# A change to a kernel

A Trainium2 kernel in raw Bass. Each change is traced through the code before it is run; then its result is given, and at the end why.

## The inputs

From the reference program:

~~~python
kernel_name = 'mk_sandwich_d1_jaxref_r8_02bf34'
~~~

The reference program's inputs, by name, type and shape:

~~~text
L0_attn_x: float32 [16, 256, 128]
L0_attn_W_in: float32 [128, 512]
L0_attn_b_in: float32 [512]
L0_attn_conv_w: float32 [256, 1, 4]
L0_attn_conv_b: float32 [256]
L0_attn_W_xp: float32 [256, 32]
L0_attn_b_xp: float32 [32]
L0_attn_W_dt: float32 [256, 256]
L0_attn_b_dt: float32 [256]
L0_attn_A_log: float32 [256, 16]
L0_attn_D_skip: float32 [256]
L0_attn_W_out: float32 [256, 128]
L0_attn_b_out: float32 [128]
L0_attn_alpha: float32 [128]
L0_attn_beta: float32 [128]
L0_ffn_weight: float32 [128, 128]
L0_ffn_bias: float32 [128]
~~~

## The kernel

This version passes the check below. Parts that the changes do not touch are left out, as marked.

~~~python
from contextlib import ExitStack
import concourse.bass as bass
from concourse import mybir
F32 = mybir.dt.float32
BF16 = mybir.dt.bfloat16
I32 = mybir.dt.int32
ALU = mybir.AluOpType
ACT = mybir.ActivationFunctionType
AX_X = mybir.AxisListType.X
P = 128
DM = 128
DI = 256
HALVES = DI // P
DS = 16
TAPS = 4
L = 256
BATCH = 16
PAIR = 2
PAIRS = BATCH // PAIR
TC = L // P
CH = PAIR * TC
TOK = PAIR * L
SG = 2
UNITS = (DS // SG) * PAIR
# ... lines 25 to 38 stand in the diff
STD_EPS = 1e-6
FP8_MAX = 448.0
EXP_BITS = 0x7F800000
# ... lines 42 to 56 stand in the diff
    def __init__(self, value, least=None):
        self.v = value
        self.least = value if least is None else least
    def plus(self, k):
        return Pair(self.v + k, self.least + k)
    def after(self, d):
        if isinstance(self.v, int):
            return self.v >= d
        assert self.least >= d
        return True
def nth(pair, per, k):
    return pair.v * per + k
def trailing(pair, par, n, lag, per=UNITS):
    if n >= lag:
        return pair, par, n - lag
    if not pair.after(1):
        return None
# ... lines 74 to 81 stand in the diff
                   W_out, b_out, alpha, beta, ffn_w, ffn_b, out):
    ctx = ExitStack()
    with ctx:
        def sb(name, shape, dt=F32):
            return ctx.enter_context(nc.sbuf_tensor(name, shape, dt))
        def ps(name, shape):
            return ctx.enter_context(nc.psum_tensor(name, shape, F32))
        def sem(name):
            return ctx.enter_context(nc.semaphore(name))
        x_all = sb("x_all", [P, (PAIRS + 1) * CH * DM])
        h2T = sb("h2T", [DM, PAIRS * TOK])
        w_in = sb("w_in", [P, 2 * DI])
        w_dt = sb("w_dt", [P, HALVES, DI])
        w_xp = sb("w_xp", [P, HALVES, 2 * DS])
        w_out = sb("w_out", [P, HALVES, DM])
        w_ffn = sb("w_ffn", [P, DM])
        w_ffnT = sb("w_ffnT", [P, DM])
        bin_c = sb("bin_c", [P, 2 * HALVES])
        cw = sb("cw", [P, HALVES, TAPS])
        w_tap = sb("w_tap", [P, TAPS, DI])
# ... lines 102 to 104 left out
        edge = sb("edge", [P, HALVES, PAIR, TAPS - 1])
# ... lines 106 to 112 left out
        bout_r = sb("bout_r", [P, DM])
        alpha_r = sb("alpha_r", [P, DM])
        beta_r = sb("beta_r", [P, DM])
        fb_r = sb("fb_r", [P, DM])
# ... lines 117 to 124 left out
        xn = sb("xn", [P, 2, CH * DM])
        xnb = sb("xnb", [P, 2, CH * DM])
        xnT = sb("xnT", [DM, PAIR, TAPS - 1 + L])
        pre = sb("pre", [P, HALVES, TOK])
        xc = sb("xc", [P, 2, HALVES, TOK])
        sz = sb("sz", [P, 2, HALVES, TOK])
        dt_v = sb("dt_v", [P, HALVES, TOK])
        dt_e = sb("dt_e", [P, HALVES, TOK])
        delta = sb("delta", [P, 2, HALVES, PAIR, L])
        u = sb("u", [P, HALVES, TOK])
        uT = sb("uT", [P, 2, CH, DI])
        Bt = sb("Bt", [P, 2, DS // SG, PAIR, TC, SG])
        Ct = sb("Ct", [P, 2, CH, DS])
        decay = sb("decay", [P, DECAYS, HALVES, PAIR, SG, L])
# ... lines 139 to 149 stand in the diff
        bmv = sb("bmv", [P, CH, 2])
        bvar = sb("bvar", [P, CH])
        bstd = sb("bstd", [P, CH])
        bstd2 = sb("bstd2", [P, CH])
        bscale = sb("bscale", [P, CH])
        bshift = sb("bshift", [P, CH])
        h2 = sb("h2", [P, CH * DM])
        amax_p = sb("amax_p", [P, PAIRS])
# ... lines 158 to 161 left out
        wq_m = sb("wq_m", [P, 3, DM])
        wqT = sb("wqT", [P, DM], BF16)
        x_top = sb("x_top", [1, 1])
        x_scale = sb("x_scale", [P, 8])
        wqT_g = sb("wqT_g", [P, DM], BF16)
        bias_g = sb("bias_g", [P, DM])
        ones_row = sb("ones_row", [1, P])
        xq = sb("xq", [P, 2, TOK], BF16)
        fst = sb("fst", [P, CH, 6])
        fmv = sb("fmv", [P, 2, CH, 2])
        flog = sb("flog", [P, CH])
        frstd = sb("frstd", [P, 2, CH])
# ... lines 174 to 183 stand in the diff
        bbank = ps("bbank", [P, BANK])
        dve_waited = sem("dve_waited")
        pool_waited = sem("pool_waited")
        x_first = sem("x_first")
        x_second = sem("x_second")
# ... lines 189 to 228 left out
        bc_ready = sem("bc_ready")
        uT_ready = sem("uT_ready")
        decay_ready = sem("decay_ready")
        diag_ready = sem("diag_ready")
        drive_ready = sem("drive_ready")
# ... lines 234 to 240 stand in the diff
        y_ready = sem("y_ready")
        gated = sem("gated")
        res_ready = sem("res_ready")
        b_step = sem("b_step")
        b_var = sem("b_var")
        b_root = sem("b_root")
        b_sum = sem("b_sum")
# ... lines 248 to 268 left out
        xq_ready = sem("xq_ready")
        f_full = sem("f_full")
        f_stats = sem("f_stats")
        f_mv = sem("f_mv")
        f_log = sem("f_log")
# ... lines 274 to 280 stand in the diff
        x_k = x_all[:, :].rearrange("p (k d) -> p k d", d=DM)
        XS_STEPS = 10
        B_STEPS = 8
        block = ctx.enter_context(nc.Block())
        first_banks = [drive[:, 0, 0, :], drive[:, 0, 1, :], drive[:, 1, 0, :], drive[:, 1, 1, :],
                       fbank[:, :], bbank[:, :], hT[:, 0, :], drive[:, 0, 0, :], drive[:, 0, 1, :]]
        def is_first(pr):
            return isinstance(pr.v, int) and pr.v == 0
        def is_last(pr):
            return isinstance(pr.v, int) and pr.v == PAIRS - 1
# ... lines 291 to 294 left out
        def back_bank(pr, k):
            if is_last(pr):
                return (bbank[:, :], fbank[:, :], drive[:, 0, 0, :], drive[:, 0, 1, :])[k]
            return bbank[:, :]
        def x_bank(early):
            return hT[:, 1, :] if early else fbank[:, :]
        def f_bank(g):
            return drive[:, g // 2 % 2, g % 2, :]
        def other(grp, par, d):
            q = grp.plus(d)
            if isinstance(q.v, int) and not 0 <= q.v < PAIRS:
# ... lines 306 to 310 left out
        def chunks(t):
            return t.rearrange("p (j d) -> p j d", d=DM)
# ... lines 313 to 319 left out
        def _(sp):
            slow = dict(allow_slow_non_contiguous=True)
            sp.dma_start(x_k[:, 0:CH, :], x_v[:, 0:CH, :]).then_inc(x_first, 16)
            sp.dma_start(w_ffn[:, :], ffn_w).then_inc(wf_loaded, 16)
            sp.dma_start(w_in[:, :], W_in).then_inc(w_in_loaded, 16)
            sp.dma_start(cw_r[:, :, :], conv_w.rearrange("(o d) a k -> o d (a k)", o=1).to_broadcast([P, DI, TAPS])).then_inc(tap_loaded, 16)
            sp.dma_start(cw[:, :, :], conv_w.rearrange("(h p) a k -> p h (a k)", p=P)).then_inc(conv_loaded, 16)
            sp.dma_start(bin_c[:, :], column(b_in), **slow).then_inc(conv_loaded, 16)
            sp.dma_start(cb[:, :], column(conv_b), **slow).then_inc(conv_loaded, 16)
            sp.dma_start(x_k[:, CH:2 * CH, :], x_v[:, CH:2 * CH, :]).then_inc(x_second, 16)
            sp.dma_start(w_dt[:, :, :], W_dt.rearrange("(h p) n -> p h n", p=P)).then_inc(wm_loaded, 16)
            sp.dma_start(bdt[:, :], column(b_dt), **slow).then_inc(wm_loaded, 16)
            sp.dma_start(w_xp[:, :, :], W_xp.rearrange("(h p) n -> p h n", p=P)).then_inc(wm_loaded, 16)
            sp.dma_start(bxp_r[:, :], row(b_xp)).then_inc(wm_loaded, 16)
            sp.dma_start(a_log[:, :, :], A_log.rearrange("(h p) n -> p h n", p=P)).then_inc(wm_loaded, 16)
            sp.dma_start(x_k[:, 2 * CH:PAIRS * CH, :], x_v[:, 2 * CH:, :]).then_inc(x_rest, 16)
            sp.dma_start(dskip[:, :], column(D_skip), **slow).then_inc(wr_loaded, 16)
            sp.dma_start(w_out[:, :, :], W_out.rearrange("(h p) n -> p h n", p=P)).then_inc(wr_loaded, 16)
            sp.dma_start(bout_r[:, :], row(b_out)).then_inc(wr_loaded, 16)
            sp.dma_start(alpha_r[:, :], row(alpha)).then_inc(wr_loaded, 16)
            sp.dma_start(beta_r[:, :], row(beta)).then_inc(wr_loaded, 16)
# ... lines 341 to 349 stand in the diff
        def _(pool):
            pool.memset(ident[:, :], 0.0).then_inc(ident_zero, 1)
            pool.memset(minus_half[:, :], -0.5).then_inc(consts_ready, 1)
            pool.memset(half[:, :], 0.5).then_inc(consts_ready, 1)
            pool.memset(ones_row[:, :], 1.0).then_inc(consts_ready, 1)
            pool.memset(x_all[:, PAIRS * TOK:], 0.0).then_inc(consts_ready, 1)
            pool.wait_ge(ident_zero, 1)
# ... lines 357 to 359 left out
            def front_root(pr):
                pool.wait_ge(ln1_var, nth(pr, 1, 1))
                if pr.after(1):
                    pool.wait_ge(xn_ready, nth(pr, 1, 0))
                nc.gpsimd.tensor_tensor(rstd1[:, :], var1[:, :], minus_half[:, :], ALU.pow).then_inc(ln1_rstd, 1)
            def front_residual(pr, par):
                pool.wait_ge(xn_ready, nth(pr, 1, 1))
                if pr.after(2):
                    pool.wait_ge(res_ready, nth(pr.plus(-1), 1, 0))
                if not pr.after(1):
                    pool.wait_ge(wr_loaded, 16 * 6)
                nc.gpsimd.tensor_tensor(chunks(xnb[:, par, :]), chunks(xn[:, par, :]), on_chunks(bout_r[:, :]), ALU.add)\
                    .then_inc(xnb_ready, 1)
            def front_u(pr, par):
                pool.wait_ge(delta_ready, nth(pr, 1, 1))
                d = delta[:, par, :, :, :].rearrange("p h b t -> p h (b t)")
                nc.gpsimd.tensor_tensor(u[:, :, :], d, xc[:, par, :, :], ALU.mult).then_inc(u_ready, 1)
            def diag_b(pr, par, n):
                g, b = n // PAIR, n % PAIR
                if n == 0:
                    pool.wait_ge(bc_ready, nth(pr, 3, 2))
                old = trailing(pr, par, n, DIAGS)
                if old:
                    pool.wait_ge(drive_ready, nth(old[0], 2 * UNITS, 2 * old[2] + 2))
                pool.sem_inc(pool_waited, 1)
                b_cols = Bt[:, par, g, b, :, :].rearrange("p c s -> p (c s)").unsqueeze(2).to_broadcast([P, TC * SG, P])
                nc.gpsimd.affine_select(out=diag[:, n % DIAGS, :, :, :].rearrange("p c s t -> p (c s) t"), in_=b_cols,
                                        compare_op=ALU.is_equal, fill=0.0, base=0, pattern=[[0, TC * SG], [-1, P]],
                                        channel_multiplier=1).then_inc(diag_ready, 1)
            def add_terms(pr, par, n):
                g, b = n // PAIR, n % PAIR
# ... lines 391 to 414 stand in the diff
                    .then_inc(b_affine, 1)
                pool.wait_ge(b_affine, nth(pr, 2, 1))
                nc.gpsimd.tensor_tensor(chunks(nrm[:, :]), chunks(nrm[:, :]), on_chunks(beta_r[:, :]), ALU.add)\
                    .then_inc(b_affine, 1)
            def back_sum(pr):
                pool.wait_ge(b_normed, nth(pr, 2, 2))
                x1 = x_all[:, bass.ds(pr.v * TOK, TOK)]
                nc.gpsimd.tensor_tensor(x1, x1, nrm[:, :], ALU.add).then_inc(b_sum, 1)
            def back_root(pr, k):
# ... lines 424 to 426 left out
            def steps_at(pr, par, at, front, back):
                nxt, npar, prv, ppar = pr.plus(1), 1 - par, pr.plus(-1), 1 - par
                if front:
                    for _ in due(POOL_STEPS, "front_root", at):
                        front_root(pr.plus(2))
                    for _ in due(POOL_STEPS, "front_residual", at):
                        front_residual(nxt, npar)
                    for _ in due(POOL_STEPS, "front_u", at):
                        front_u(nxt, npar)
                if back:
                    for _ in due(POOL_STEPS, "sum_states", at):
                        sum_states(prv, ppar)
                    for _ in due(POOL_STEPS, "back_gate", at):
# ... lines 440 to 446 left out
            def slot(pr, par, front, back, units=UNITS):
                for n in range(units):
# ... lines 449 to 453 left out
                    old = trailing(pr, par, n, LAG_A)
# ... lines 455 to 459 left out
            nc.gpsimd.tensor_scalar(b_minus[:, :], bin_c[:, 0:HALVES], -1.0, None, ALU.mult).then_inc(edge_step, 1)
            nc.gpsimd.tensor_copy(cw_upto[:, 0, :], cw[:, :, 0]).then_inc(edge_step, 1)
            for tap in range(1, TAPS):
                pool.wait_ge(edge_step, 1 + tap)
                nc.gpsimd.tensor_tensor(cw_upto[:, tap, :], cw_upto[:, tap - 1, :], cw[:, :, tap], ALU.add).then_inc(edge_step, 1)
            for first in range(TAPS - 1):
                nc.gpsimd.tensor_tensor(edge[:, :, :, first],
                                        cw_upto[:, TAPS - 2 - first, :].unsqueeze(2).to_broadcast([P, HALVES, PAIR]),
                                        b_minus[:, :].unsqueeze(2).to_broadcast([P, HALVES, PAIR]), ALU.mult)\
                    .then_inc(edge_ready, 1)
            pool.wait_ge(edge_step, 1 + TAPS)
            nc.gpsimd.tensor_tensor(in_bias[:, :], cw_upto[:, TAPS - 1, :], bin_c[:, 0:HALVES], ALU.mult).then_inc(edge_ready, 1)
            pool.wait_ge(edge_ready, TAPS)
            nc.gpsimd.tensor_tensor(in_bias[:, :], in_bias[:, :], cb[:, :], ALU.add).then_inc(edge_ready, 1)
            front_root(Pair(1))
            for n in range(LEAD):
                diag_b(Pair(0), 0, n)
            front_residual(Pair(0), 0)
            slot(Pair(0), 0, True, False)
            with pool.Fori(0, (PAIRS - 2) // 2) as i:
                for k in range(2):
                    slot(Pair(i * 2 + (1 + k), 1 + k), 1 - k, True, True)
            slot(Pair(PAIRS - 1), 1, False, True)
            slot(Pair(PAIRS), 0, False, False, LAG_A)
            for k in range(3):
                back_root(Pair(PAIRS - 1), k)
            def round_up(grp, par):
# ... lines 487 to 504 stand in the diff
            def front_xnT(pr, early=False):
                act.wait_ge(xnT_full, nth(pr, 1, 1))
                nc.scalar.activation(xnT[:, :, TAPS - 1:], x_bank(early).rearrange("p (b t) -> p b t", b=PAIR), ACT.Copy)\
                    .then_inc(xnT_ready, 1)
            def normalize(dst, src, shift, scale):
                for j in range(CH):
                    last = nc.scalar.activation(dst(j), src(j), ACT.Identity, bias=shift[:, j:j + 1], scale=scale[:, j:j + 1])
                return last
            def part(t):
                return lambda j: t[:, DM * j:DM * j + DM]
            def tokens(pr):
                return lambda j: x_all[:, bass.ds(pr.v * TOK + DM * j, DM)]
            def front_norm(pr, par):
                act.wait_ge(ln1_shift, nth(pr, 1, 1))
                if pr.after(2):
                    act.wait_ge(xnb_ready, nth(pr.plus(-1), 1, 0))
                normalize(part(xn[:, par, :]), tokens(pr), shift1, rstd1).then_inc(xn_ready, 1)
            def back_norms(pr, k):
# ... lines 523 to 529 left out
            def front_xin(pr, h):
# ... lines 531 to 541 left out
            def front_silu_z(pr, par, h):
                act.wait_ge(front_full, nth(pr, 9, 3 + h))
                if pr.after(2):
                    act.wait_ge(gated, nth(pr.plus(-2), 1, 1))
# ... lines 546 to 551 left out
            def front_dt(pr, m):
# ... lines 553 to 555 left out
            def front_exp(pr):
                act.wait_ge(dt_low, nth(pr, 1, 1))
                nc.scalar.activation(dt_e[:, :, :], dt_e[:, :, :], ACT.Exp).then_inc(sp_exp, 1)
            def front_log(pr):
                act.wait_ge(sp_exp, nth(pr, 1, 1))
                nc.scalar.activation(dt_e[:, :, :], dt_e[:, :, :], ACT.Ln, bias=1.0).then_inc(sp_log, 1)
            def front_uT(pr, par, k):
                act.wait_ge(front_full, nth(pr, 9, 8 + k))
                nc.scalar.activation(uT[:, par, 2 * k:2 * k + 2, :],
                                     front_bank(pr, 7 + k).rearrange("p (j d) -> p j d", d=DI), ACT.Copy)\
                    .then_inc(uT_ready, 1)
            def exp_decay(pr, par, m):
# ... lines 568 to 570 left out
                old = trailing(pr, par, PAIR * g + 1, PAIR * DECAYS)
                if old:
                    act.wait_ge(scan_done, nth(old[0], 2 * UNITS, 2 * old[2] + h + 1))
                for s in range(SG):
                    last = nc.scalar.activation(decay[:, g % DECAYS, h, :, s, 1:], delta[:, par, h, :, 1:],
                                                ACT.Exp, scale=a_neg[:, h, SG * g + s:SG * g + s + 1])
                last.then_inc(decay_ready, 1)
            def scale_c(pr, par, n, c):
                g, b = n // PAIR, n % PAIR
# ... lines 580 to 594 stand in the diff
                act.wait_ge(back_full, nth(pr, 4, 4))
                nc.scalar.activation(h2T[:, bass.ds(pr.v * TOK, TOK)], back_bank(pr, 3), ACT.Copy).then_inc(h2T_ready, 1)
            def steps_at(pr, par, at, front, back):
                nxt, npar, prv = pr.plus(1), 1 - par, pr.plus(-1)
                if front:
                    for _ in due(ACT_STEPS, "front_norm", at):
                        front_norm(pr.plus(2), par)
                    for k in due(ACT_STEPS, "front_xin", at):
                        front_xin(nxt, k)
                    for _ in due(ACT_STEPS, "silu_table", at):
                        load_table(SILU_TABLE)
                    for k in due(ACT_STEPS, "front_silu", at):
# ... lines 607 to 610 left out
                    for _ in due(ACT_STEPS, "exp_table", at):
                        load_table(EXP_LN_TABLE)
                    for _ in due(ACT_STEPS, "front_xnT", at):
                        front_xnT(pr.plus(2))
                    for m in due(ACT_STEPS, "front_dt", at):
                        front_dt(nxt, m)
                    for _ in due(ACT_STEPS, "front_exp", at):
                        front_exp(nxt)
                    for _ in due(ACT_STEPS, "front_log", at):
# ... lines 620 to 627 left out
            def slot(pr, par, front, back, units=UNITS):
                for n in range(units):
# ... lines 630 to 636 left out
                    old = trailing(pr, par, n, LAG_C)
# ... lines 638 to 655 left out
            act.sem_inc(xc_ready, 1)
# ... lines 657 to 667 left out
            front_uT(Pair(0), 0, 0)
            for m in range(1, max(HALVES, DECAY_LEAD)):
                exp_decay(Pair(0), 0, m)
            front_xnT(Pair(1), early=True)
            slot(Pair(0), 0, True, False)
            with act.Fori(0, (PAIRS - 2) // 2) as i:
                for k in range(2):
                    slot(Pair(i * 2 + (1 + k), 1 + k), 1 - k, True, True)
            slot(Pair(PAIRS - 1), 1, False, True)
            slot(Pair(PAIRS), 0, False, False, LAG_C)
            for k in range(3):
                back_norms(Pair(PAIRS - 1), k)
            def scale_x(grp, par):
                act.wait_ge(h2T_ready, nth(grp, 1, 1))
                if grp.after(2):
                    act.wait_ge(r_ready, grp.v - 1)
                nc.scalar.activation(tq[:, par, :], h2T[:, bass.ds(grp.v * TOK, TOK)], ACT.Copy,
# ... lines 685 to 694 stand in the diff
                last.then_inc(f_norm, 1)
            def last_root(grp, par):
                if grp.v == 0:
                    act.wait_ge(xs_step, XS_STEPS)
                act.wait_ge(f_mv, nth(grp, 1, 1))
# ... lines 700 to 702 left out
            def tail(grp, par):
                old, new = other(grp, par, -2), other(grp, par, 2)
                if old:
                    last_root(*old)
                if new:
                    scale_x(*new)
                if old:
                    last_norm(*old)
            act.wait_ge(xs_step, 3)
            in_turn(tail, range(-2, PAIRS + 2))
        @block.tensor
        def _(pe):
# ... lines 715 to 723 left out
            def front_transpose(pr, par, free=None, early=False):
# ... lines 725 to 727 left out
                for j in range(CH):
                    last = nc.tensor.transpose(x_bank(early)[:, P * j:P * j + P], xn[:, par, DM * j:DM * j + DM], ident[:, :])
                last.then_inc(xnT_full, 1)
            def front_in(pr, k):
# ... lines 732 to 747 left out
            def front_dt(pr, par, m):
# ... lines 749 to 753 left out
                for h in range(HALVES):
                    last = nc.tensor.matmul(front_bank(pr, 4 + m), w_dt[:, h, P * m:P * m + P], xc[:, par, h, :],
                                            start=(h == 0), stop=(h == HALVES - 1))
                last.then_inc(front_full, 1)
            def front_bc(pr, par):
                bank_free(front_read, pr, 6)
                for j in range(CH):
                    for h in range(HALVES):
                        last = nc.tensor.matmul(front_bank(pr, 6)[:, 2 * DS * j:2 * DS * (j + 1)], xc[:, par, h, P * j:P * j + P],
                                                w_xp[:, h, :], start=(h == 0), stop=(h == HALVES - 1))
                last.then_inc(front_full, 1)
            def front_ut(pr, k):
# ... lines 766 to 772 left out
                for jj in range(2):
                    j = 2 * k + jj
                    for h in range(HALVES):
                        last = nc.tensor.transpose(dst[:, DI * jj + P * h:DI * jj + P * h + P],
                                                   u[:, h, P * j:P * j + P], ident[:, :])
                last.then_inc(front_full, 1)
            def drive_unit(pr, par, n):
# ... lines 780 to 783 left out
                old = trailing(pr, par, n, 2)
                for h in range(HALVES):
                    if old:
                        pe.wait_ge(scan_done, nth(old[0], 2 * UNITS, 2 * old[2] + h + 1))
                    dst = drive[:, n % 2, h, :].rearrange("p (s t) -> p s t", s=SG)
                    for c in range(TC):
                        last = nc.tensor.matmul(dst[:, :, P * c:P * c + P], uT[:, par, TC * b + c, P * h:P * h + P],
                                                diag[:, n % DIAGS, c, :, :], start=True, stop=True)
                    last.then_inc(drive_ready, 1)
            def transpose_states(pr, par, n, c):
                if c == 0:
                    pe.wait_ge(scan_done, nth(pr, 2 * UNITS, 2 * n + 2))
                old = trailing(pr, par, n, 1)
                if old:
                    if old[2] // PAIR in DIRECT:
                        pe.wait_ge(direct_done, nth(old[0], DIRECTS, directs(turn(DIRECT, old[2]), SG - 1, c)))
                    else:
                        pe.wait_ge(term_ready, nth(old[0], TC * SCALED_N, TC * turn(SCALED_G, old[2]) + c + 1))
                for s in range(SG):
                    for h in range(HALVES):
                        last = nc.tensor.transpose(hT[:, c, DI * s + P * h:DI * s + P * h + P],
                                                   state[:, n % STATES, h, s, P * c:P * c + P], ident[:, :])
                last.then_inc(hT_ready, 1)
            def back_y(pr, h):
                if h == 0:
                    pe.wait_ge(ysum_ready, nth(pr, 2, 2))
                bank_free(back_read, pr, h)
                for j in range(CH):
                    last = nc.tensor.transpose(back_bank(pr, h)[:, P * j:P * j + P], ysumT[:, j, P * h:P * h + P], ident[:, :])
                last.then_inc(back_full, 1)
            def back_out(pr):
                pe.wait_ge(gated, nth(pr, 1, 1))
# ... lines 816 to 822 stand in the diff
                pe.wait_ge(h2_ready, nth(pr, 1, 1))
                bank_free(back_read, pr, 3)
                if uT_next:
                    pe.wait_ge(uT_ready, nth(pr.plus(2), 2, 2))
                for j in range(CH):
                    last = nc.tensor.transpose(back_bank(pr, 3)[:, P * j:P * j + P], h2[:, DM * j:DM * j + DM], ident[:, :])
                last.then_inc(back_full, 1)
            def steps_at(pr, par, at, front, back):
                nxt, npar, prv = pr.plus(1), 1 - par, pr.plus(-1)
                if front:
                    for k in due(PE_STEPS, "front_in", at):
                        front_in(nxt, k)
                    for _ in due(PE_STEPS, "front_transpose", at):
                        front_transpose(pr.plus(2), par, (sz_ready, nth(nxt, 2, 2)))
                    for m in due(PE_STEPS, "front_dt", at):
                        front_dt(nxt, npar, m)
                    for _ in due(PE_STEPS, "front_bc", at):
                        front_bc(nxt, npar)
                    for k in due(PE_STEPS, "front_ut", at):
                        front_ut(nxt, k)
                if back:
                    for h in due(PE_STEPS, "back_y", at):
                        back_y(prv, h)
                    for _ in due(PE_STEPS, "back_out", at):
                        back_out(prv)
                    for _ in due(PE_STEPS, "back_transpose", at):
                        back_transpose(prv, front)
            def slot(pr, par, front, back, units=UNITS):
                for n in range(units):
# ... lines 852 to 854 left out
                    old = trailing(pr, par, n, LAG_T)
# ... lines 856 to 883 left out
            for h in range(HALVES):
                pe.wait_ge(xin_ready, 1 + h)
                for m in range(HALVES):
                    last = nc.tensor.matmul(front_bank(Pair(0), 4 + m), w_dt[:, h, P * m:P * m + P], xc[:, 0, h, :],
                                            start=(h == 0), stop=(h == HALVES - 1))
                    if h == HALVES - 1:
                        last.then_inc(front_full, 1)
# ... lines 891 to 894 left out
            for h in range(HALVES):
                pe.wait_ge((half_u, u_ready)[h], 1)
                for k in range(2):
                    for jj in range(2):
                        j = 2 * k + jj
                        last = nc.tensor.transpose(front_bank(Pair(0), 7 + k)[:, DI * jj + P * h:DI * jj + P * h + P],
                                                   u[:, h, P * j:P * j + P], ident[:, :])
                    if h == HALVES - 1:
                        last.then_inc(front_full, 1)
# ... lines 904 to 909 left out
            last_pair = Pair(PAIRS - 1)
            keep_warm(drive[:, 1, 1, :], 28)
            pe.wait_ge(h2T_ready, PAIRS - 1)
# ... lines 913 to 919 left out
            def tail(grp, par):
# ... lines 921 to 927 left out
                for j in range(CH):
                    last = nc.tensor.matmul(f_bank(grp.v)[:, DM * j:DM * j + DM], xq[:, par, P * j:P * j + P],
                                            wqT_g[:, :], start=False, stop=(j == CH - 1))
                last.then_inc(f_full, 1)
            in_turn(tail, range(PAIRS))
        @block.vector
        def _(dve):
            def front_stats(pr):
                for j in range(CH):
                    nc.vector.bn_stats(st[:, j, :], x_all[:, bass.ds(pr.v * TOK + DM * j, DM)]).then_inc(ln1_stats, 1)
                dve.wait_ge(ln1_stats, nth(pr, CH, CH))
                dve.sem_inc(dve_waited, 1)
# ... lines 940 to 942 left out
                nc.vector.tensor_scalar(var1[:, :], mv[:, :, 1], LN_EPS, None, ALU.add).then_inc(ln1_var, 1)
            def front_shift(pr):
                dve.wait_ge(ln1_rstd, nth(pr, 1, 1))
                nc.vector.scalar_tensor_tensor(out=shift1[:, :], in0=mv[:, :, 0], scalar=-1.0, in1=rstd1[:, :],
                                               op0=ALU.mult, op1=ALU.mult).then_inc(ln1_shift, 1)
            def front_low(pr):
# ... lines 949 to 951 left out
            def front_bc(pr, par):
# ... lines 953 to 959 left out
                nc.vector.tensor_tensor(Ct[:, par, :, :], bc[:, :, :, DS:].rearrange("p b c n -> p (b c) n"),
                                        on_chunks(bxp_r[:, DS:]), ALU.add).then_inc(bc_ready, 1)
            def front_delta(pr, par):
# ... lines 963 to 965 left out
            def scan_half(pr, par, n, h):
                g, b = n // PAIR, n % PAIR
                old = trailing(pr, par, n, STATES)
                if old and h == 0:
                    dve.wait_ge(hT_ready, nth(old[0], 2 * UNITS, 2 * old[2] + 2))
# ... lines 971 to 973 left out
                nc.vector.tensor_tensor_scan(state[:, n % STATES, h, :, :].rearrange("p s t -> p (s t)"),
                                             decay[:, g % DECAYS, h, b, :, :].rearrange("p s t -> p (s t)"),
                                             drive[:, n % 2, h, :], 0.0, ALU.mult, ALU.add).then_inc(scan_done, 1)
            def add_direct(pr, par, n):
                g, b = n // PAIR, n % PAIR
                if g not in DIRECT:
                    return
                j = turn(DIRECT, n)
                if j == 0 and pr.after(1):
                    dve.wait_ge(ysum_ready, nth(pr.plus(-1), PAIR, 0))
                for s in range(SG):
                    for c in range(TC):
                        a = acc_d[:, par, b, c, :]
                        src = hT[:, c, DI * s:DI * s + DI]
                        by = Ct[:, par, TC * b + c, SG * g + s:SG * g + s + 1]
                        if s == 0:
                            dve.wait_ge(hT_ready, nth(pr, 2 * UNITS, 2 * n + c + 1))
                        if j < PAIR and s == 0:
                            nc.vector.tensor_scalar(a, src, by, None, ALU.mult).then_inc(direct_done, 1)
                        else:
                            dve.wait_ge(direct_done, nth(pr, DIRECTS, directs(j, 0, c) if s else directs(j - PAIR, SG - 1, c)))
                            nc.vector.scalar_tensor_tensor(out=a, in0=src, scalar=by, in1=a, op0=ALU.mult, op1=ALU.add)\
                                .then_inc(direct_done, 1)
            def back_y(pr, par, h):
                dve.wait_ge(back_full, nth(pr, 4, h + 1))
                nc.vector.scalar_tensor_tensor(out=yv[:, h, :], in0=xc[:, par, h, :], scalar=dskip[:, h:h + 1],
# ... lines 1000 to 1006 stand in the diff
                for j in range(CH):
                    last = nc.vector.bn_stats(bst[:, j, :], src(j))
                last.then_inc(b_step, 1)
                b_wait(pr, k + 1)
                dve.sem_inc(dve_waited, 1)
                for j in range(CH):
                    last = nc.vector.bn_aggr(bmv[:, j, :], bst[:, j, :])
                last.then_inc(b_step, 1)
                b_wait(pr, k + 2)
            def shift_by(scale):
                nc.vector.scalar_tensor_tensor(out=bshift[:, :], in0=bmv[:, :, 0], scalar=-1.0, in1=scale[:, :],
                                               op0=ALU.mult, op1=ALU.mult).then_inc(b_shift, 1)
            def part(t):
                return lambda j: t[:, DM * j:DM * j + DM]
            def back_res(pr, par):
                dve.wait_ge(back_full, nth(pr, 4, 3))
                dve.wait_ge(xnb_ready, nth(pr, 1, 1))
                nc.vector.tensor_tensor(res[:, :], back_bank(pr, 2), xnb[:, par, :], ALU.add).then_inc(res_ready, 1)
            def back_spread(pr, par):
                dve.wait_ge(res_ready, nth(pr, 1, 1))
                stats_of(pr, part(res), 0)
                nc.vector.tensor_scalar(bvar[:, :], bmv[:, :, 1], DM / (DM - 1.0), None, ALU.mult).then_inc(b_var, 1)
            def back_block_scale(pr, par):
                dve.wait_ge(b_root, nth(pr, 3, 1))
                nc.vector.tensor_scalar(bstd2[:, :], bstd[:, :], STD_EPS, None, ALU.add).then_inc(b_step, 1)
# ... lines 1032 to 1035 left out
            def back_block_affine(pr, par):
# ... lines 1037 to 1045 left out
                nc.vector.tensor_scalar(bvar[:, :], bmv[:, :, 1], LN_EPS, None, ALU.add).then_inc(b_var, 1)
# ... lines 1047 to 1049 left out
            def back_sum(pr, par):
                if is_last(pr):
                    dve.wait_ge(b_normed, nth(pr, 2, 2))
                    x1 = x_all[:, bass.ds(pr.v * TOK, TOK)]
                    nc.vector.tensor_tensor(x1, x1, nrm[:, :], ALU.add).then_inc(b_sum, 1)
                dve.wait_ge(b_sum, nth(pr, 1, 1))
                dve.sem_inc(dve_waited, 1)
                stats_of(pr, lambda j: x_all[:, bass.ds(pr.v * TOK + DM * j, DM)], 6)
                nc.vector.tensor_scalar(bvar[:, :], bmv[:, :, 1], LN_EPS, None, ALU.add).then_inc(b_var, 1)
# ... lines 1059 to 1063 left out
            def back_amax(pr):
# ... lines 1065 to 1067 left out
            def back_h2T(pr):
                dve.wait_ge(back_full, nth(pr, 4, 4))
                nc.vector.tensor_copy(h2T[:, bass.ds(pr.v * TOK, TOK)], back_bank(pr, 3)).then_inc(h2T_ready, 1)
# ... lines 1071 to 1090 left out
            def slot(pr, par, front, back):
                for n in range(UNITS):
# ... lines 1093 to 1095 left out
                    old = trailing(pr, par, n, LAG_D)
# ... lines 1097 to 1099 left out
            def fp8_scale(amax, dst, s, k):
# ... lines 1101 to 1104 left out
                nc.vector.tensor_scalar(dst[:, 1:2], dst[:, 2:3], FP8_MAX, None, ALU.mult).then_inc(s, 1)
# ... lines 1106 to 1120 left out
            for tap in range(TAPS):
                nc.vector.tensor_tensor(w_tap[:, tap, :], w_in[:, 0:DI], cw_r[:, :, tap], ALU.mult).then_inc(taps_ready, 1)
# ... lines 1123 to 1127 left out
            nc.vector.tensor_scalar(t, w_ffnT[:, :], wq_scale[:, 1:2], None, ALU.mult).then_inc(wq_step, 1)
# ... lines 1129 to 1131 left out
            nc.vector.tensor_scalar(m, m, FP8_LEAST, ROUND_AT, ALU.max, ALU.mult).then_inc(wq_step, 1)
            dve.wait_ge(wq_step, 6)
            nc.vector.tensor_tensor(r, t, m, ALU.add).then_inc(wq_step, 1)
# ... lines 1135 to 1140 left out
            nc.vector.tensor_scalar(dt_v[:, 1, :], front_bank(Pair(0), 5), bdt[:, 1:2], None, ALU.add).then_inc(dt_ready, 1)
# ... lines 1142 to 1146 left out
            nc.vector.tensor_scalar(a_neg[:, :, :], a_exp[:, :, :], -1.0, None, ALU.mult).then_inc(a_neg_ready, 1)
            front_bc(Pair(0), 0)
            d = delta[:, 0, :, :, :].rearrange("p h b t -> p h (b t)")
            for h in range(HALVES):
# ... lines 1151 to 1154 left out
                nc.vector.tensor_tensor(u[:, h, :], d[:, h, :], xc[:, 0, h, :], ALU.mult).then_inc((half_u, u_ready)[h], 1)
            dve.wait_ge(front_full, 9)
            nc.vector.tensor_copy(uT[:, 0, 2:4, :], front_bank(Pair(0), 8).rearrange("p (j d) -> p j d", d=DI))\
# ... lines 1158 to 1160 left out
            slot(Pair(0), 0, True, False)
            with dve.Fori(0, (PAIRS - 2) // 2) as i:
                for k in range(2):
                    slot(Pair(i * 2 + (1 + k), 1 + k), 1 - k, True, True)
            slot(Pair(PAIRS - 1), 1, False, True)
# ... lines 1166 to 1176 stand in the diff
            for step in NORM_STEPS:
                step(last_pair, 1)
            back_amax(last_pair)
            dve.wait_ge(amax_ready, PAIRS)
            nc.vector.tensor_reduce(amax_1[:, :], amax_p[:, :], AX_X, ALU.max).then_inc(x_local, 1)
            dve.wait_ge(x_row, 1)
            nc.vector.tensor_reduce(x_top[:, :], hT[0:1, 1, 0:P], AX_X, ALU.max).then_inc(x_max, 1)
            back_h2T(last_pair)
            dve.wait_ge(x_global, 1)
            fp8_scale(hT[:, 1, P:P + 1], x_scale, xs_step, 0)
            def to_units():
                inverse, g, s_, sg, eps = (x_scale[:, k:k + 1] for k in range(3, 8))
                nc.vector.tensor_scalar(inverse, x_scale[:, 0:1], wq_scale[:, 0:1], 1.0 / FP8_MAX ** 2,
                                        ALU.mult, ALU.mult).then_inc(xs_step, 1)
# ... lines 1191 to 1195 left out
                nc.vector.tensor_scalar(sg, g, s_, None, ALU.mult).then_inc(xs_step, 1)
                nc.vector.tensor_scalar(wqT_g[:, :], wqT[:, :], g, None, ALU.mult).then_inc(xs_step, 1)
                dve.wait_ge(xs_step, 8)
                nc.vector.tensor_scalar(bias_g[:, :], fb_r[:, :], sg, None, ALU.mult).then_inc(xs_step, 1)
                nc.vector.tensor_scalar(eps, sg, sg, LN_EPS, ALU.mult, ALU.mult).then_inc(xs_step, 1)
# ... lines 1201 to 1207 left out
            def rounded(grp, par):
# ... lines 1209 to 1211 left out
                nc.vector.tensor_tensor(xq[:, par, :], rq[:, par, :], mq[:, par, :], ALU.subtract).then_inc(xq_ready, 1)
            def last_stats(grp, par):
# ... lines 1214 to 1216 left out
                for j in range(CH):
                    last = nc.vector.bn_stats(fst[:, j, :], f_bank(grp.v)[:, DM * j:DM * j + DM])
                last.then_inc(f_stats, 1)
                dve.wait_ge(f_stats, nth(grp, 1, 1))
                dve.sem_inc(dve_waited, 1)
                for j in range(CH):
                    last = nc.vector.bn_aggr(fmv[:, par, j, :], fst[:, j, :])
                last.then_inc(f_mv, 1)
            def shift(grp, par):
                dve.wait_ge(f_rstd, nth(grp, 1, 1))
                nc.vector.scalar_tensor_tensor(out=fshift[:, par, :], in0=fmv[:, par, :, 0], scalar=-1.0,
                                               in1=frstd[:, par, :], op0=ALU.mult, op1=ALU.mult).then_inc(f_shift, 1)
            def tail(grp, par):
                this, new = other(grp, par, 0), other(grp, par, 1)
# ... lines 1231 to 1262 left out
~~~

## The check

Each version is built for the chip and then run in the instruction-level simulator with its race detector on. The run must end, and the outputs must be finite and agree with the reference within bounds. A version can fail by a data race, a semaphore race, a deadlock, NaN or inf, wrong values, a read of memory that it has not written, or a refusal by the build. The simulator fills memory that was never written with NaN and refuses most reads of bytes that still belong to an earlier tile. The race detector takes semaphore waits and drains, with what follows from them, as order. Queue order serves between TensorE's matmuls and transposes, except in the row-tile case below; on another engine it does not order a compute instruction's write after an earlier compute instruction's read, whatever the distance. It also counts as data races, when nothing orders them, two engines on one PSUM bank and 32-partition quadrant, reads included; two matmuls from different row tiles of one tiling mode into one bank and quadrant; and two Pool instructions in which different Q7 cores both read or both write the same 16 partitions, the cores being counted from each operand's start partition. A wait on an engine's compute instruction covers its earlier compute instructions. Most reads of SBUF or PSUM bytes last written under another tensor's name are refused, padding included.

## Change 1, to the kernel above

~~~diff
--- before.py
+++ after.py
@@ -25,14 +25,14 @@
 BANK = 512
 EXP_LN_TABLE = 6
 SILU_TABLE = 18
-LAG_T, LAG_C, LAG_A = 2, 3, 5
+LAG_T, LAG_C, LAG_A = 2, 3, 4
 LEAD = 3
 DECAY_LEAD = 1
 DECAYS, DIAGS, STATES, TERMS = 2, 4, 4, 4
-DIRECT = (3, 7)
+DIRECT = (3, 6, 7)
 SCALED_G = tuple(g for g in range(DS // SG) if g not in DIRECT)
 SCALED_N = PAIR * len(SCALED_G)
-SUMS = PAIR + 2 * (SCALED_N - PAIR)
+ADDS = SCALED_N // PAIR - 1
 DIRECTS = 2 * TC * PAIR * len(DIRECT)
 LAG_D = 2
 LN_EPS = 1e-5
@@ -42,15 +42,15 @@
 FP8_LEAST = 2.0 ** -6
 SOFTPLUS_LINEAR = 40.0
 ROUND_AT = 1.5 * 2.0 ** 20
-POOL_STEPS = dict(front_root=(0,), front_residual=(21,), front_u=(25,), back_gate=(9,), back_affine=(20,),
-                  back_sum=(25,), sum_states=(7,), back_root=(16, 22, 27))
-ACT_STEPS = dict(back_h2T=(47,), front_xin=(4, 9), silu_table=(21,), front_silu=(21, 22, 23), exp_table=(23,),
-                 front_norm=(14,), front_xnT=(23,), front_dt=(29, 30), front_exp=(35,), front_log=(36,),
-                 front_uT=(42, 46), back_norms=(31, 39, 45))
-PE_STEPS = dict(front_in=(3, 6, 15, 21), front_transpose=(23,), front_dt=(24, 29), front_bc=(37,),
-                front_ut=(40, 42), back_y=(13, 16), back_out=(20,), back_transpose=(45,))
-DVE_STEPS = dict(front_stats=(1,), front_shift=(2,), front_low=(19,), front_bc=(25,), front_delta=(24,),
-                 back_y=(8, 10), back_norms=(11, 13, 17, 21, 24, 27, 27), back_amax=(31,))
+POOL_STEPS = dict(front_root=(3,), front_residual=(24,), front_u=(25,), back_gate=(11,), back_affine=(21,),
+                  back_sum=(25,), sum_states=(6,), back_root=(13, 22, 27))
+ACT_STEPS = dict(back_h2T=(47,), front_xin=(8, 9), silu_table=(21,), front_silu=(21, 22, 23), exp_table=(23,),
+                 front_norm=(14,), front_xnT=(23,), front_dt=(29, 30), front_exp=(35,), front_log=(37,),
+                 front_uT=(42, 46), back_norms=(32, 40, 45))
+PE_STEPS = dict(front_in=(0, 6, 15, 21), front_transpose=(23,), front_dt=(24, 28), front_bc=(37,),
+                front_ut=(40, 41), back_y=(12, 14), back_out=(19,), back_transpose=(45,))
+DVE_STEPS = dict(front_stats=(1,), front_shift=(1,), front_low=(19,), front_bc=(25,), front_delta=(24,),
+                 back_y=(8, 9), back_norms=(12, 13, 17, 21, 24, 27, 27), back_amax=(31,))
 def due(steps, name, at):
     return [k for k, place in enumerate(steps[name]) if place == at]
 class Pair:
@@ -74,8 +74,6 @@
     return pair.plus(-1), 1 - par, n - lag + per
 def turn(groups, n):
     return PAIR * groups.index(n // PAIR) + n % PAIR
-def sums(j):
-    return j + 1 if j < PAIR else PAIR + 2 * (j - PAIR + 1)
 def directs(j, s, c):
     return 2 * TC * j + TC * s + c + 1
 def build_sandwich(nc, x, W_in, b_in, conv_w, conv_b, W_xp, b_xp, W_dt, b_dt, A_log, D_skip,
@@ -139,11 +137,10 @@
         diag = sb("diag", [P, DIAGS, TC, SG, P])
         state = sb("state", [P, STATES, HALVES, SG, L])
         term = sb("term", [P, TERMS, TC, SG, DI])
-        acc = sb("acc", [P, 2, PAIR, TC, DI])
+        acc = sb("acc", [P, 2, PAIR, TC, SG, DI])
         acc_d = sb("acc_d", [P, 2, PAIR, TC, DI])
         ysumT = sb("ysumT", [P, CH, DI])
         yv = sb("yv", [P, HALVES, TOK])
-        yg = sb("yg", [P, HALVES, TOK])
         res = sb("res", [P, CH * DM])
         nrm = sb("nrm", [P, CH * DM])
         bst = sb("bst", [P, CH, 6])
@@ -174,10 +171,10 @@
         fshift = sb("fshift", [P, 2, CH])
         state_flat = state[:, :, :, :, :].rearrange("p r h s t -> p (r h s t)")
         term_flat = term[:, :, :, :, :].rearrange("p r c s t -> p (r c s t)")
-        tq, mq, rq, fo = (state_flat[:, 2 * TOK * k:2 * TOK * (k + 1)].rearrange("p (r n) -> p r n", r=2)
-                          for k in range(4))
+        tq, mq, rq = (state_flat[:, 2 * TOK * k:2 * TOK * (k + 1)].rearrange("p (r n) -> p r n", r=2)
+                          for k in range(3))
         cw_r = state_flat[:, 0:DI * TAPS].rearrange("p (d k) -> p d k", k=TAPS)
-        fn = term_flat[:, 0:2 * TOK].rearrange("p (r n) -> p r n", r=2)
+        fn = term_flat[:, 0:4 * TOK].rearrange("p (r n) -> p r n", r=4)
         drive = ps("drive", [P, 2, HALVES, SG * L])
         hT = ps("hT", [P, TC, SG * DI])
         fbank = ps("fbank", [P, BANK])
@@ -234,7 +231,8 @@
         scan_done = sem("scan_done")
         hT_ready = sem("hT_ready")
         term_ready = sem("term_ready")
-        sum_done = sem("sum_done")
+        sum_done = [sem("sum_done_first"), sem("sum_done_second")]
+        ysum_part = sem("ysum_part")
         direct_done = sem("direct_done")
         ysum_ready = sem("ysum_ready")
         back_full = sem("back_full")
@@ -274,7 +272,7 @@
         f_rstd = sem("f_rstd")
         f_shift = sem("f_shift")
         f_norm = sem("f_norm")
-        f_out = sem("f_out")
+        x1_stored = sem("x1_stored")
         stored = [sem("stored_even"), sem("stored_odd")]
         x_v = x.rearrange("b l d -> (b l) d").rearrange("(k p) d -> p k d", p=P)
         out_v = out.rearrange("b l d -> (b l) d").rearrange("(k p) d -> p k d", p=P)
@@ -341,9 +339,10 @@
             sp.dma_start(fb_r[:, :], row(ffn_b)).then_inc(wr_loaded, 16)
             with sp.Fori(0, PAIRS // 2) as i:
                 for par in range(2):
-                    grp = Pair(i * 2 + par, par)
-                    sp.wait_ge(f_out, nth(grp, 1, 1))
-                    sp.dma_start(out_v[:, bass.ds(grp.v * CH, CH), :], chunks(fo[:, par, :])).then_inc(stored[par], 16)
+                    pr = Pair(i * 2 + par, par)
+                    sp.wait_ge(b_sum, nth(pr, 1, 1))
+                    sp.dma_start(out_v[:, bass.ds(pr.v * CH, CH), :], x_k[:, bass.ds(pr.v * CH, CH), :]).then_inc(x1_stored, 16)
+            sp.wait_ge(x1_stored, 16 * PAIRS)
             for par in range(2):
                 sp.wait_ge(stored[par], 16 * PAIRS // 2)
         @block.gpsimd
@@ -391,24 +390,26 @@
                 if g in DIRECT:
                     return
                 j = turn(SCALED_G, n)
+                if j < PAIR:
+                    return
                 pool.wait_ge(term_ready, nth(pr, TC * SCALED_N, TC * (j + 1)))
-                a, new = acc[:, par, b, :, :], term[:, j % TERMS, :, :, :]
-                if j < PAIR:
-                    nc.gpsimd.tensor_tensor(a, new[:, :, 0, :], new[:, :, 1, :], ALU.add).then_inc(sum_done, 1)
-                    return
-                pool.wait_ge(sum_done, nth(pr, SUMS, sums(j - PAIR)))
-                nc.gpsimd.tensor_tensor(a, a, new[:, :, 0, :], ALU.add).then_inc(sum_done, 1)
-                pool.wait_ge(sum_done, nth(pr, SUMS, sums(j) - 1))
-                nc.gpsimd.tensor_tensor(a, a, new[:, :, 1, :], ALU.add).then_inc(sum_done, 1)
+                k = j // PAIR - 1
+                if k or pr.after(1):
+                    pool.wait_ge(sum_done[b], nth(pr, 16 * ADDS, 16 * k))
+                pool.sem_inc(pool_waited, 1)
+                pool.dma_start(acc[:, par, b, :, :, :], term[:, j % TERMS, :, :, :], accum_op=ALU.add)\
+                    .then_inc(sum_done[b], 16)
             def sum_states(pr, par):
-                pool.wait_ge(sum_done, nth(pr, SUMS, SUMS))
                 pool.wait_ge(direct_done, nth(pr, DIRECTS, DIRECTS))
                 for b in range(PAIR):
-                    nc.gpsimd.tensor_tensor(ysumT[:, TC * b:TC * b + TC, :], acc[:, par, b, :, :],
-                                            acc_d[:, par, b, :, :], ALU.add).then_inc(ysum_ready, 1)
+                    total = ysumT[:, TC * b:TC * b + TC, :]
+                    pool.wait_ge(sum_done[b], nth(pr, 16 * ADDS, 16 * ADDS))
+                    nc.gpsimd.tensor_tensor(total, acc[:, par, b, :, 0, :], acc[:, par, b, :, 1, :], ALU.add).then_inc(ysum_part, 1)
+                    pool.wait_ge(ysum_part, nth(pr, PAIR, b + 1))
+                    nc.gpsimd.tensor_tensor(total, total, acc_d[:, par, b, :, :], ALU.add).then_inc(ysum_ready, 1)
             def back_gate(pr, par):
                 pool.wait_ge(y_ready, nth(pr, 2, 2))
-                nc.gpsimd.tensor_tensor(yg[:, :, :], yv[:, :, :], sz[:, par, :, :], ALU.mult).then_inc(gated, 1)
+                nc.gpsimd.tensor_tensor(yv[:, :, :], yv[:, :, :], sz[:, par, :, :], ALU.mult).then_inc(gated, 1)
             def back_affine(pr):
                 pool.wait_ge(b_normed, nth(pr, 2, 1))
                 nc.gpsimd.tensor_tensor(chunks(nrm[:, :]), chunks(nrm[:, :]), on_chunks(alpha_r[:, :]), ALU.mult)\
@@ -487,18 +488,18 @@
                 pool.wait_ge(t_ready, nth(grp, 1, 1))
                 pool.wait_ge(m_step, nth(grp, 2, 2))
                 nc.gpsimd.tensor_tensor(rq[:, par, :], tq[:, par, :], mq[:, par, :], ALU.add).then_inc(r_ready, 1)
-            def last_sum(grp, par):
+            def add_to_out(grp, par):
                 pool.wait_ge(f_norm, nth(grp, 1, 1))
-                if grp.after(2):
-                    pool.wait_ge(stored[par], (grp.v - par) * 8)
-                nc.gpsimd.tensor_tensor(fo[:, par, :], fn[:, par, :], x_all[:, bass.ds(grp.v * TOK, TOK)], ALU.add)\
-                    .then_inc(f_out, 1)
+                pool.dma_start(out_v[:, CH * grp.v:CH * grp.v + CH, :], chunks(fn[:, grp.v % 4, :]), accum_op=ALU.add)\
+                    .then_inc(stored[par], 16)
             def tail(grp, par):
                 old, new = other(grp, par, -3), other(grp, par, 1)
-                if old:
-                    last_sum(*old)
                 if new:
                     round_up(*new)
+                if old:
+                    if old[0].v == 0:
+                        pool.wait_ge(x1_stored, 16 * PAIRS)
+                    add_to_out(*old)
             in_turn(tail, range(-1, PAIRS + 3))
         @block.scalar
         def _(act):
@@ -580,15 +581,18 @@
                 if g in DIRECT:
                     return
                 j = turn(SCALED_G, n)
-                if c == 0:
+                if c == 0 and j >= PAIR:
                     old = trailing(pr, par, j, TERMS, SCALED_N)
+                    if old and old[2] < PAIR:
+                        old = trailing(*old, TERMS, SCALED_N)
                     if old:
-                        act.wait_ge(sum_done, nth(old[0], SUMS, sums(old[2])))
+                        act.wait_ge(sum_done[old[2] % PAIR], nth(old[0], 16 * ADDS, 16 * (old[2] // PAIR)))
                 if j == 0 and c == 0:
                     act.wait_ge(bc_ready, nth(pr, 3, 3))
                 act.wait_ge(hT_ready, nth(pr, 2 * UNITS, 2 * n + c + 1))
                 for s in range(SG):
-                    last = nc.scalar.activation(term[:, j % TERMS, c, s, :], hT[:, c, DI * s:DI * s + DI], ACT.Copy,
+                    into = acc[:, par, b, c, s, :] if j < PAIR else term[:, j % TERMS, c, s, :]
+                    last = nc.scalar.activation(into, hT[:, c, DI * s:DI * s + DI], ACT.Copy,
                                                 scale=Ct[:, par, TC * b + c, SG * g + s:SG * g + s + 1])
                 last.then_inc(term_ready, 1)
             def back_h2T(pr):
@@ -685,10 +689,10 @@
                                      scale=x_scale[:, 1:2]).then_inc(t_ready, 1)
             def last_norm(grp, par):
                 act.wait_ge(f_shift, nth(grp, 1, 1))
-                if grp.after(2):
-                    act.wait_ge(f_out, grp.v - 1)
-                for j in range(CH):
-                    last = nc.scalar.activation(fn[:, par, DM * j:DM * j + DM],
+                if grp.after(4):
+                    act.wait_ge(stored[par], (grp.v - par) * 8 - 16)
+                for j in range(CH):
+                    last = nc.scalar.activation(fn[:, grp.v % 4, DM * j:DM * j + DM],
                                                 f_bank(grp.v)[:, DM * j:DM * j + DM],
                                                 ACT.Identity, bias=fshift[:, par, j:j + 1],
                                                 scale=frstd[:, par, j:j + 1])
@@ -816,7 +820,7 @@
                 bank_free(back_read, pr, 2)
                 for j in range(CH):
                     for h in range(HALVES):
-                        last = nc.tensor.matmul(back_bank(pr, 2)[:, DM * j:DM * j + DM], yg[:, h, P * j:P * j + P],
+                        last = nc.tensor.matmul(back_bank(pr, 2)[:, DM * j:DM * j + DM], yv[:, h, P * j:P * j + P],
                                                 w_out[:, h, :], start=(h == 0), stop=(h == HALVES - 1))
                 last.then_inc(back_full, 1)
             def back_transpose(pr, uT_next=True):
@@ -1000,7 +1004,7 @@
                                                in1=back_bank(pr, h), op0=ALU.mult, op1=ALU.add).then_inc(y_ready, 1)
             def back_gate(pr, par):
                 dve.wait_ge(y_ready, nth(pr, 2, 2))
-                nc.vector.tensor_tensor(yg[:, :, :], yv[:, :, :], sz[:, par, :, :], ALU.mult).then_inc(gated, 1)
+                nc.vector.tensor_tensor(yv[:, :, :], yv[:, :, :], sz[:, par, :, :], ALU.mult).then_inc(gated, 1)
             def b_wait(pr, k):
                 dve.wait_ge(b_step, nth(pr, B_STEPS, k))
             def stats_of(pr, src, k):
@@ -1166,11 +1170,13 @@
             last_pair = Pair(PAIRS - 1)
             for n in range(UNITS - LAG_D, UNITS):
                 add_direct(last_pair, 1, n)
-            dve.wait_ge(sum_done, nth(last_pair, SUMS, SUMS))
             dve.wait_ge(direct_done, nth(last_pair, DIRECTS, DIRECTS))
             for b in range(PAIR):
-                nc.vector.tensor_tensor(ysumT[:, TC * b:TC * b + TC, :], acc[:, 1, b, :, :],
-                                        acc_d[:, 1, b, :, :], ALU.add).then_inc(ysum_ready, 1)
+                total = ysumT[:, TC * b:TC * b + TC, :]
+                dve.wait_ge(sum_done[b], nth(last_pair, 16 * ADDS, 16 * ADDS))
+                nc.vector.tensor_tensor(total, acc[:, 1, b, :, 0, :], acc[:, 1, b, :, 1, :], ALU.add).then_inc(ysum_part, 1)
+                dve.wait_ge(ysum_part, nth(last_pair, PAIR, b + 1))
+                nc.vector.tensor_tensor(total, total, acc_d[:, 1, b, :, :], ALU.add).then_inc(ysum_ready, 1)
             for h in range(HALVES):
                 back_y(last_pair, 1, h)
             back_gate(last_pair, 1)
~~~

### Trace

1. Hunks in order.
 - Constants: LAG_A is 4 and DIRECT is (3, 6, 7). SCALED_G becomes (0,1,2,4,5), SCALED_N 10, ADDS 4, DIRECTS 24; the step tables shift, and `sums` goes.
 - Buffers: `acc` gains an SG axis and `yg` goes. `fo` goes and `fn` has four slots over `term_flat`.
 - Semaphores: `sum_done` becomes two, `ysum_part` and `x1_stored` are new, `f_out` goes.
 - SP: stores x1 to `out` per pair.
 - Pool: `add_terms` becomes an accumulating DMA, `sum_states` two adds per b, `back_gate` in place, `add_to_out` an accumulating DMA to DRAM.
 - ScalarE: `scale_c` writes `acc` for j < 2; `last_norm` uses slot `grp.v % 4` and a new wait.
 - TensorE: `back_out` reads `yv`.
 - VectorE: `back_gate` in place, last pair's sums in two adds.

2. Space. `acc` goes from 8192 to 16384 bytes per partition and `yg` frees 4096: net +4096. The printed tensors after the change:
 - `x_all` 18432, `h2T` 16384, weights, taps and rows through `fb_r` 12640: 47456.
 - `xn` through `dt_e` 38936: 86392. `delta`, `u`, `uT`, `Bt`, `Ct` 21504: 107896.
 - `decay`, `diag`, `state`, `term` 57344: 165240. `acc`, `acc_d`, `ysumT`, `yv` 32768: 198008.
 - `res` through `amax_p` 6384: 204392. `wq_m` through `fshift` 5396: 209788.
 
 Against about 208 KiB that leaves about 3,000 bytes for the names in left-out lines (`ident` 512 and small columns among those used). The exact total cannot be formed; no overflow shows.

3. Are the `term` slots safe from ScalarE overwriting a DMA's source? Pair 0: j=2..5 have no earlier user; for j=4, `old` is j=0, below PAIR, and the second `trailing` returns None. j=6 takes old j=2 and waits `sum_done[0]` ≥ 16·1, the first b=0 add. In pair 1, j=2 gives old j=8 and waits for 64, every b=0 add of pair 0; j=3 does the same for b=1. Then j=4 waits only for 48 (old j=6) although slot 0 was last used by j=8. The earlier wait for 64 on the same ScalarE stream covers that. Slots hold.

4. Can two adds on one `sum_done[b]` be in flight? `pool.wait_ge(sum_done[b], nth(pr, 16 * ADDS, 16 * k))` precedes each DMA but pair 0's first for each b, with k=0 of pair 1 waiting for 64. Each later one waits for the full previous count, so one is in flight per semaphore. The initial `acc` write is ordered by `term_ready` ≥ 2(j+1), which includes ScalarE's earlier j−2. The DMA is issued from Pool, fp32 SBUF to SBUF; the Trainium skill on DMA assigns accumulation to that path.

5. Does ScalarE overwrite `acc[par]` while pair pr−2 is still summed? `sum_states(pr−2)` ends in `ysum_ready`, TensorE `back_y` waits for it, then `y_ready`, `gated`, and `back_full`. `back_res` waits for `back_full` and leads to b_var and b_root; the body of ScalarE's `back_norms` is not printed. TensorE itself runs `back_out` of pr−2 before pair pr's transposes, and ScalarE waits for `hT_ready` of those. That is an order.

6. `sum_states`: the first add raises `ysum_part`, waited as 2·pr+b+1, then the second add reads `total`. `ysumT`'s previous TensorE read is covered because Pool's `back_gate` of the previous pair waited for `y_ready`, which follows `back_full` 1 and 2. `acc_d` reuse is guarded by `ysum_ready`, raised by the second add, which reads `acc_d`.

7. In-place `yv`: the next write is VectorE's `back_y` of the next pair, waiting for `back_full` ≥ 4·pr+1. Those TensorE transposes follow the `back_out` matmuls that read `yv`, and completion covers earlier TensorE instructions. Closed.

8. Direct units: j runs 0..5 and `directs(5,1,1)` = 24, equal to DIRECTS. Group 6 accumulates onto group 3, group 7 onto group 6, each waited.

9. SP stores: `b_sum` ≥ pr+1 precedes the read of x1. `x1_stored` is awaited only at its total, 128, by Pool before its first accumulate, so DRAM writes precede accumulates. The final waits on `stored` are also totals, 64 each.

10. Now `fn` reuse. ScalarE for group 4 waits `act.wait_ge(stored[par], (grp.v - par) * 8 - 16)` = 16 on `stored[0]`. That means "group 0's DMA done". Which DMAs can have raised `stored[0]` by then? Groups 0, 2, 4, 6 all use it, and `add_to_out` has no wait between them: only `f_norm` precedes each.

11. Can group 2's DMA be issued before that wait is met? Pool's tail at position 5 runs `round_up(6)` then `add_to_out(2)`. It needs `f_norm` ≥ 3, raised by `last_norm(2)` in ScalarE's tail 4, and `t_ready` 7 from the same tail. ScalarE's wait for group 4 is in its tail 6. Nothing makes group 2's DMA wait for group 0's completion, nor for ScalarE's wait. So groups 0 and 2 can both be in flight while ScalarE waits for 16.

12. Could issue order on Pool close it? The Trainium skill's DMA page says that each of 16 engines posts its own +1 independently and that two in-flight DMAs sharing a semaphore can let a wait pass early; it asks for one semaphore per in-flight slot. Here there are four slots and two semaphores. Part of group 0's 16 plus part of group 2's can make 16. The removed code waited in `last_sum` for `stored[par]` ≥ (v − par)·8, the full total, so only one store per parity was pending.

13. The same holds for group 5 (`stored[1]` ≥ 16 with groups 1 and 3), group 6 (32 with group 4 possibly issued) and group 7. If the wait passes early, `fn[:, 0, :]` is overwritten while group 0's DMA still reads it: a data race, as a consequence of the ambiguous wait.

14. Other `fn` matters: four slots cover 2048 of `term_flat`'s 4096 elements, i.e. term slots 0 and 1. Their last DMA reads end before VectorE's last-pair sums, which lead to the x scale and so to `last_norm`.

15. Weighing: the main loop's waits hold in the printed lines. The fault is in the tail, where a partial-count wait on `stored[par]` can be met by either of two unordered accumulating DMAs. The order is missing structurally, so a race detector should report it whatever the timing; the overwritten `fn` slot is the secondary data race. Forecast: a semaphore race at the wait on `stored[0]` for group 4.

Verdict before the run: it fails with a semaphore race (chance of passing: 14 in 100).

### Result

The version failed with a semaphore race.

~~~text
SemaphoreRace: Activation (I-1892) waits for semaphore $195 stored_even >= 16, which can be met by Pool (I-788) (incremented it to 16) and also by Pool (I-798) (incremented it to 32): on hardware the wait may pass after either.
~~~

## Trying a fix

Steps 10 to 13 found this fault. The refused wait, `stored_even >= 16`, is ScalarE's for group 4 in `last_norm`; Pool's I-788 and I-798, reaching 16 and 32, are the accumulating DMAs of groups 0 and 2 in `add_to_out`, which have no completion order. Each DMA must wait for its parity's previous total.

~~~diff
--- before.py
+++ after.py
@@ -490,4 +490,6 @@
                 nc.gpsimd.tensor_tensor(rq[:, par, :], tq[:, par, :], mq[:, par, :], ALU.add).then_inc(r_ready, 1)
             def add_to_out(grp, par):
+                if grp.after(2):
+                    pool.wait_ge(stored[par], (grp.v - par) * 8)
                 pool.wait_ge(f_norm, nth(grp, 1, 1))
                 pool.dma_start(out_v[:, CH * grp.v:CH * grp.v + CH, :], chunks(fn[:, grp.v % 4, :]), accum_op=ALU.add)\
~~~

Group 2's DMA now starts after `stored[0]` reaches 16, group 4's after 32 and group 6's after 48; the odd groups follow alike. Increments outside ScalarE's counts of 16 and 32 are therefore ordered after the counted ones. The awaited DMAs are already issued, so no cycle appears, and buffers, semaphores and final totals stay as they were. The remaining risk is a second race that the first message hid, in the left-out lines or the reused buffers. Chance of passing: 85 in 100.

The patched version passed the check.

The run confirms that completion order between same-parity accumulates removes the race; the patched version was not run on a chip. The patch cures the fault but adds more order than needed: group 2's DMA can no longer overlap group 0's, and likewise for later pairs of one parity. The cause's "must wait for its parity's previous total" is too strong: one semaphore per `fn` slot would also do.

## Why change 1 failed

For a wait for at least a count of DMA increments, an increment outside the count is safe only when it is ordered after the wait or after the increments counted. Group 2's was ordered after neither. Before the change, `last_norm` reused `fn` after `f_out`, which Pool's own add raised once it had read the slot.

A chip could be harmed: by the Trainium skill's DMA page the wait may pass early, and slot 0 could be overwritten while group 0's DMA still reads it (not run on a chip).

The trace in hindsight. Step 12 decided it, with step 11 showing that groups 0 and 2 can be in flight together. The counts recompute: 16 for groups 4 and 5, 32 for 6 and 7, DIRECTS 24, 209788 bytes.

Step 10 is false in "only `f_norm` precedes each": group 0 also follows the `x1_stored` wait for 128, and `round_up`'s `t_ready` and `m_step` waits come between the DMAs. Step 11's conclusion holds, but it passes over `round_up(6)`'s `m_step` wait, whose VectorE tail is partly unprinted; the message settles that doubt. Step 5 also leans on unprinted slot bodies, and step 2 cannot total the left-out tensors. The patched version keeps the main-loop lines those steps examine, and passed.

To carry over. When a compute store becomes a DMA and a per-transfer wait is dropped, count how many DMAs on one semaphore can be in flight at each wait for less than the total of all issued; give each buffer slot its own semaphore and issue the slot's next DMA only after the wait for the last one, or wait for the previous full count before issuing. An increment outside the count is also safe when its DMA is issued after the wait itself.
